# A change to a kernel

A Trainium2 kernel in raw Bass. Each change is traced through the code before it is run; then its result is given, and at the end why.

## The inputs

From the reference program:

~~~python
kernel_name = 'mk_sandwich_d2_jaxref_r8_1a3faf'
~~~

The reference program's inputs, by name, type and shape:

~~~text
L0_attn_x: float32 [1, 2048, 128]
L0_attn_WQ: float32 [128, 128]
L0_attn_WK: float32 [128, 128]
L0_attn_WV: float32 [128, 128]
L0_attn_WO: float32 [128, 128]
L0_ffn_fast_b: float32 [16, 16]
L0_ffn_w_fc: float32 [512, 128]
L0_ffn_w_proj: float32 [128, 512]
L0_ffn_u: float32 [512, 16]
L0_ffn_v: float32 [16, 128]
L0_ffn_gate: float32 []
L1_attn_W_in: float32 [512, 128]
L1_attn_conv_w: float32 [256, 1, 4]
L1_attn_conv_b: float32 [256]
L1_attn_W_x: float32 [96, 256]
L1_attn_W_dt: float32 [256, 64]
L1_attn_b_dt: float32 [256]
L1_attn_A_log: float32 [256, 16]
L1_attn_D_param: float32 [256]
L1_attn_W_out: float32 [128, 256]
L1_ffn_W: float32 [128, 128]
L1_ffn_b: float32 [128]
L1_ffn_lora_down: float32 [4, 100]
L1_ffn_lora_up: float32 [50, 4]
L1_ffn_down_aux: float32 [100, 128]
L1_ffn_up_aux: float32 [128, 50]
~~~

## The kernel

This version passes the check below. Parts that the changes do not touch are left out, as marked.

~~~python
from contextlib import ExitStack
import numpy as np
import concourse.bass as bass
from concourse import mybir
ALU = mybir.AluOpType
ACT = mybir.ActivationFunctionType
AX = mybir.AxisListType
F32 = mybir.dt.float32
BF16 = mybir.dt.bfloat16
I32 = mybir.dt.int32
P = 128
S = 2048
D = 128
HEADS, DK = 16, 8
TILES = S // P
CW = 512
CHUNKS = S // CW
TPC = CW // P
QUADS = HEADS // 4
UNITS = CHUNKS * QUADS
HIDDEN, RANK = 512, 16
HT = HIDDEN // P
DI, NST, DTR, CONV = 256, 16, 64, 4
HALVES = DI // P
# ... lines 25 to 29 left out
SPLIT_Q = (0, 0, 1, 1, 0, 2)
SPLIT_K = (0, 1, 0, 1, 2, 0)
ROWS = ROUND * DK
HALF = 64
NORMS = 8
# ... lines 35 to 37 left out
PAIRS = GROUPS // 2
SUBS = 32 // CPG
def build(nc, a):
    ctx = ExitStack()
    with ctx:
        def sb(name, shape, dt=F32):
            return ctx.enter_context(nc.sbuf_tensor(name, shape, dt))
        def sem(name):
            return ctx.enter_context(nc.semaphore(name))
        banks = ctx.enter_context(nc.psum_tensor("bank", [P, 8, CW], F32))
        bank = [banks[:, i, :] for i in range(8)]
# ... lines 49 to 53 left out
        xn = sb("xn", [P, 2, TPC, D])
        xT = sb("xT", [P, 4 + S])
        xTc = [xT[:, 4 + CW * c:4 + CW * (c + 1)] for c in range(CHUNKS)]
        stats = sb("stats", [P, 2 * TILES, 6])
        moments = sb("moments", [P, NORMS * TILES, 2])
        lnvar = sb("lnvar", [P, NORMS * TILES])
        rstd = sb("rstd", [P, NORMS * TILES])
        nrm = sb("nrm", [P, 2, TPC, D])
        arena_q = sb("arena_q", [P, 8192])
# ... lines 63 to 68 left out
        probs = sb("probs", [P, 3, 4, CW])
# ... lines 70 to 74 left out
        oT = sb("oT", [P, 2, CW])
        resid = oT
        rsum = sb("rsum", [P, 2, TPC, 4])
        attn = sb("attn", [P, 2, TPC, D])
        attnT = sb("attnT", [P, CW])
        sub = xT[:, 4:].rearrange("p (i e) -> p i e", e=D)
        xc = arena_q[:, 0:4096].rearrange("p (h t) -> p h t", h=2)
        sz = arena_q[:, 4096:8192].rearrange("p (h t) -> p h t", h=2)
        delta = arena_k[:, 0:4096].rearrange("p (h t) -> p h t", h=2)
        dxc = arena_k[:, 4096:8192].rearrange("p (h t) -> p h t", h=2)
        ring = arena_v[:, :].rearrange("p (r t) -> p r t", t=CW)
        NB, NH, NHC = 2, 2, 4
        bu_ring = [ring[:, i:i + 2, :] for i in (0, 2)]
        h_ring = [ring[:, i:i + 2, :] for i in (4, 6)]
        hc_ring = [ring[:, i:i + 2, :] for i in (8, 10, 12, 14)]
        flat = parts[:, :, :, :, :].rearrange("p a m s t -> p (a m s t)")
        b_rep = flat[:, 0:2 * S].bitcast(F32)
# ... lines 92 to 98 left out
        ident = sb("ident", [P, P])
        ident_b = sb("ident_b", [P, P], BF16)
        centre = sb("centre", [P, P])
        w_stats, w_mean = sb("w_stats", [P, 2, 6]), sb("w_mean", [P, 2, 2])
        squares = sb("squares", [P, 3 * TILES])
        ones = sb("ones", [P, P])
# ... lines 105 to 107 left out
        sel = sb("sel", [P, SUBS, P])
        head_rows = sb("head_rows", [P, 2, 2, DK], BF16)
        pick = sb("pick", [P, 2, 3, 2, P], BF16)
        k_ones = sb("k_ones", [P, 1])
        gather = sb("gather", [P, SUBS, 32])
        w_qkvo = sb("w_qkvo", [P, 4, D])
        w_fc = probs[:, 0, 0, :].rearrange("p (m e) -> p m e", m=HT)
        w_pj = probs[:, 0, 1, :]
        fb = sb("fb", [RANK, RANK])
        w_u = sb("w_u", [P, HT, RANK])
        w_v = sb("w_v", [RANK, D])
        gate = sb("gate", [P, 1])
        w_in = probs[:, 0, 2, :].rearrange("p (m e) -> p m e", m=4)
        conv_w = sb("conv_w", [P, HALVES, CONV])
        conv_b = sb("conv_b", [P, HALVES])
        w_x = probs[0:96, 0, 3, 0:DI]
# ... lines 124 to 128 left out
        w_out = probs[:, 0, 3, DI:]
        w_l = probs[:, 1, 0, 0:D]
        b_l = sb("b_l", [1, D])
        l_down = sb("l_down", [LR, DDIM])
        l_up = sb("l_up", [UDIM, LR])
        d_aux = probs[0:DDIM, 1, 0, D:2 * D]
        u_aux = probs[:, 1, 0, 2 * D:2 * D + UDIM]
        tern_fc = attn[:, 0, :, :]
        tern_pj = attn[:, 1, :, :].rearrange("p i e -> p (i e)")
        tmp_w = nrm[:, :, :, :].rearrange("p a i e -> p a (i e)")
        scl = sb("scl", [P, 3, HT + 1])
        fcT = sb("fcT", [P, HIDDEN])
        pjT = sb("pjT", [P, HT, D])
        uT = probs[0:RANK, 1, 1, :]
        fbT = probs[0:RANK, 1, 2, 0:RANK]
        q1 = probs[0:RANK, 1, 2, D:2 * D]
        w_tap = probs[:, 2, 0:2, :].rearrange("p a t -> p (a t)").rearrange("p (k h e) -> p k h e", k=CONV, h=HALVES)
        tapT = sb("tapT", [P, CONV, DI])
        zT = sb("zT", [P, DI])
        wxT = sb("wxT", [P, HALVES, 96])
        wdtT = sb("wdtT", [DTR, DI])
        woutT = sb("woutT", [P, HALVES, D])
# ... lines 151 to 153 left out
        ldT = probs[0:DDIM, 1, 2, 16:16 + LR]
        luT = probs[0:LR, 1, 2, 32:32 + UDIM]
# ... lines 156 to 158 left out
        wlT = sb("wlT", [P, D])
# ... lines 160 to 162 left out
        y_a, y_b = probs[:, 0, 0:2, :], probs[:, 0, 2, :]
# ... lines 164 to 168 left out
        eps_col = sb("eps_col", [P, 1])
# ... lines 170 to 178 left out
        def prep_bank(n):
            return bank[6 + n % 2]
# ... lines 181 to 186 left out
        y_ps = bank[6]
        tail_ps = bank[7]
        def mamba_bank(c):
# ... lines 190 to 195 stand in the diff
            c, r = divmod(m, GROUPS)
            hf, r = divmod(r, GROUPS // HALVES)
            return c, hf, r % 4, r // 4
        bc_rows = nc.dram_tensor("bc_rows", (2 * NST, S), F32, kind="Internal").ap()
        scratch = nc.dram_tensor("split_parts", (2, 3, P, S), BF16, kind="Internal").ap()
# ... lines 201 to 207 stand in the diff
        lnvar_of = [sem(f"lnvar{k}") for k in range(8)]
        rstd_of = [sem(f"rstd{k}") for k in range(8)]
        dve_step = sem("dve_step")
        act_step = sem("act_step")
        xn_done = [sem(f"xn_done{k}") for k in range(4)]
        xT_ps = [sem(f"xT_ps{k}") for k in range(4)]
        xT_done = [sem(f"xT_done{k}") for k in range(4)]
        prep_dve, prep_pe, prep_act = sem("prep_dve"), sem("prep_pe"), sem("prep_act")
# ... lines 216 to 221 left out
        scales_done, ternary_done = sem("scales_done"), sem("ternary_done")
# ... lines 223 to 225 left out
        sT_ps, exp_done, pv_done, pv_taken = sem("sT_ps"), sem("exp_done"), sem("pv_done"), sem("pv_taken")
        oT_ps, attn_done, attnT_ps, attnT_done = sem("oT_ps"), sem("attn_done"), sem("attnT_ps"), sem("attnT_done")
        wo_ps, sub_done = sem("wo_ps"), sem("sub_done")
        x1_done, x2_done, x3_done, x4_done = (sem(f"x{i}_done") for i in range(1, 5))
# ... lines 230 to 234 left out
        bt_ps, diag_done, bm_ps, bnd_b_done, bnd_abs, bnd_exp, bnd_done = (sem(n) for n in ("bt_ps", "diag_done", "bm_ps", "bnd_b_done", "bnd_abs", "bnd_exp", "bnd_done"))
        over_done, over_ps, flag_done = sem("over_done"), sem("over_ps"), sem("flag_done")
        delta_ps, dxc_in, decay_done, bu_done, h_done, hc_done, hc_used = (
# ... lines 238 to 244 stand in the diff
        squared = {k: sem(f"squared{k}") for k in (5, 6, 7)}
        nrm_done, x_uncentred = sem("nrm_done"), sem("x_uncentred")
        unit = [(u // QUADS, u % QUADS) for u in range(UNITS)]
        pieces = [[(i, m, g) for g in range(c + 1) for i in range(TPC) for m in range(2)] for c, _ in unit]
        steps = [TPC * (c + 1) for c, _ in unit]
# ... lines 250 to 259 left out
        def piece_keys(v, p):
            i, _, g = pieces[v][p]
            return CW if g < unit[v][0] else P * (i + 1)
        def deal_pieces():
# ... lines 264 to 272 left out
            at, done = [], 0
            for s in range(STEPS):
# ... lines 275 to 279 left out
                at.append(order[done:upto])
                done = upto
            return at
        pieces_at = deal_pieces()
        turn_at = [[FIRST - 1]] + [[v for v in range(FIRST, UNITS) if (v, len(pieces[v]) - 1) in pieces_at[s - 1]]
                                   for s in range(1, STEPS)]
        def halves(s):
# ... lines 287 to 292 stand in the diff
            jobs += [("max", u)] * (u < FIRST - 1)
        for u in range(UNITS):
            for j in range(steps[u]):
                s_ = step_base[u] + j
                for half in halves(s_):
                    jobs += [("piece", piece_base[v] + p) for v, p in half]
# ... lines 299 to 304 stand in the diff
            return slot_banks(job_at[kind, n])
        LAG = 3
        step_unit = [(u, j) for u in range(UNITS) for j in range(steps[u])]
        weigh_at = [[] for _ in range(2 * STEPS + LAG + 2)]
        for s_, (u, j) in enumerate(step_unit):
# ... lines 310 to 316 left out
        Y_AT, YOUT_AT, SQUARE5, NORM5, ADD5, SQUARE6, NORM6 = 2, 4, 4, 5, 5, 7, 8
        XT3_AT, TAKE3_AT, FIN_AT, SQUARE7, NORM7, ADD7 = 9, 9, 10, 11, 12, 12
        SUM_LAG = 3
        Q = CHUNKS * PAIRS
        block = ctx.enter_context(nc.Block())
        @block.sync
        def _(sp):
            xr = a["L0_attn_x"][0].rearrange("(i p) e -> p i e", p=P)
            for c in range(CHUNKS):
                sp.dma_start(x[:, TPC * c:TPC * (c + 1), :], xr[:, TPC * c:TPC * (c + 1), :]).then_inc(x_in[c], 16)
                if c == 0:
                    for n, w in enumerate(("WQ", "WK", "WV", "WO")):
                        sp.dma_start(w_qkvo[:, n, :], a[f"L0_attn_{w}"]).then_inc(wqkv_in, 16)
            def pad_keys():
                sp.wait_ge(consts, PADS_SET)
# ... lines 332 to 358 left out
            def stack_q(c):
                for par in range(2):
                    for t in range(ROUND):
                        src = scratch[0, SPLIT_Q[t]].rearrange("(hp par d) t -> par d hp t", par=2, d=DK)[par]
                        row = HALF * par + DK * t
                        sp.dma_start(qs[row:row + DK, c % 2, :, :], src[:, :, CW * c:CW * (c + 1)]).then_inc(stacked[c], 16)
            def stack_k(c):
                for par in range(2):
                    for t in range(ROUND):
                        src = scratch[1, SPLIT_K[t]].rearrange("(hp par d) t -> par d hp t", par=2, d=DK)[par]
# ... lines 369 to 378 left out
            sp.wait_ge(parts_stored[1], 32)
            stack_q(1)
            stack_k(1)
            for u, (c, quad) in enumerate(unit):
                if u in (4, 6):
                    store_parts(u // 2)
                    sp.wait_ge(parts_stored[u // 2], 32)
                    stack_k(u // 2)
                for c2 in range(2, CHUNKS):
                    if u in next(t for t in turn_at[step_base[QUADS * (c2 - 1)]:] if t)[:1]:
                        sp.wait_ge(sT_ps, 4 * step_base[QUADS * (c2 - 1)])
                        stack_q(c2)
                sp.wait_ge(maxT_done, u + 1)
# ... lines 392 to 395 left out
            for c in range(CHUNKS):
                t = slice(CW * c, CW * (c + 1))
                sp.wait_ge(dtl_done, c + 1)
                sp.dma_start(bc_rows[:, t], dtl[DTR:96, c % 2, :]).then_inc(bc_kept, 16)
                sp.wait_ge(bc_kept, 16 * (c + 1))
                for k, dst in enumerate((b_rep, c_rep)):
# ... lines 402 to 411 stand in the diff
                ins.then_inc(consts, 1)
                pool.wait_ge(consts, n)
            chained(nc.gpsimd.memset(ident[:], 1.0), 1)
            chained(nc.gpsimd.affine_select(out=ident[:], in_=ident[:], compare_op=ALU.is_equal, fill=0.0, base=0,
                                            pattern=[[-1, P]], channel_multiplier=1), 2)
            nc.gpsimd.memset(ones[:], 1.0).then_inc(consts, 1)
            nc.gpsimd.memset(xT[:, 0:4], 0.0).then_inc(consts, 1)
            nc.gpsimd.tensor_copy(ident_b[:], ident[:]).then_inc(consts, 1)
            nc.gpsimd.tensor_scalar(centre[:], ident[:], 1.0 / D, None, ALU.subtract).then_inc(consts, 1)
# ... lines 421 to 483 left out
            for u, (c, quad) in enumerate(unit):
# ... lines 485 to 490 left out
                for j in range(TPC * c, steps[u]):
                    s_ = step_base[u] + j
                    q0 = P * (j - TPC * c)
                    for m in range(2):
                        pool.wait_ge(exp_done, 4 * s_ + 2 * m + 2)
                        now = probs[:, s_ % 3, 2 * m:2 * m + 2, q0:q0 + P]
# ... lines 497 to 515 left out
            def gate_y(c, hf):
                now = sz[:, hf, CW * c:CW * (c + 1)]
# ... lines 518 to 520 left out
                pool.wait_ge(y_clip, n)
                nc.gpsimd.tensor_tensor(now, y_a[:, hf, :], now, ALU.mult).then_inc(y_done, 1)
            def add_normed(c, n, done):
                xs = x[:, TPC * c:TPC * (c + 1), :]
                pool.wait_ge(nrm_done, n)
                nc.gpsimd.tensor_tensor(xs, xs, nrm[:, 0, :, :], ALU.add).then_inc(done, 1)
            def weigh_states(q):
                t = slice(CW * (q // PAIRS), CW * (q // PAIRS + 1))
                pool.wait_ge(h_done, 2 * (q + 1))
                if q >= NHC:
                    pool.wait_ge(hc_used, 2 * (q - NHC + 1))
                c_of_t = c_rep[:, t].rearrange("p (a t) -> p a t", a=1).to_broadcast([P, 2, CW])
                nc.gpsimd.tensor_tensor(hc_ring[q % NHC], h_ring[q % NH], c_of_t, ALU.mult).then_inc(hc_done, 1)
            clip_input(0)
            for q in range(Q):
# ... lines 536 to 540 left out
                if q + 1 < Q:
# ... lines 542 to 544 left out
                if i == Y_AT + PAIRS // HALVES:
                    gate_y(c, 0)
                if c and i == ADD5:
# ... lines 548 to 557 stand in the diff
            def transposed_chunk(k, c, src, dst):
                for i in range(TPC):
                    ins = tr(dst[:, P * i:P * (i + 1)], src[:, c % 2, i, :], ident[:, :])
                ins.then_inc(xT_ps[k], 1)
            def first_transpose(c):
                pe.wait_ge(xn_done[0], c + 1)
                if c:
                    pe.wait_ge(xT_done[0], c)
                transposed_chunk(0, c, xn, bank[0])
            def qkv(c):
                pe.wait_ge(xT_done[0], c + 1)
# ... lines 569 to 576 left out
                mm(q_bank(c, 0), w_qkvo[:, 0, :], xTc[c], start=True, stop=True).then_inc(qkv_ps, 1)
                mm(q_bank(c, 1), w_qkvo[:, 1, :], xTc[c], start=True, stop=True).then_inc(qkv_ps, 1)
# ... lines 579 to 604 left out
            def slot(n):
                if n < 2:
                    pe.wait_ge(stack_dve, 4)
                else:
                    pe.wait_ge(prep_act, n - 1)
                return prep_bank(n)
# ... lines 611 to 635 left out
            ins.then_inc(prep_pe, 1)
            first_transpose(3)
            for g in range(2):
# ... lines 639 to 645 left out
                ins.then_inc(prep_pe, 1)
            qkv(3)
            b6 = slot(6)
            mm(b6[0:RANK, 0:D], fbT[:, :], w_v[:, :], start=True, stop=True)
            mm(b6[0:LR, P:2 * P], ldT[:, :], d_aux[:, :], start=True, stop=True,
               skip_group_check=True).then_inc(prep_pe, 1)
            b7 = slot(7)
            pe.wait_ge(prep_act, 7)
            mm(b7[0:UDIM, 0:D], luT[:, :], r1[:, :], start=True, stop=True).then_inc(prep_pe, 1)
            b8 = slot(8)
# ... lines 656 to 675 stand in the diff
            pe.wait_ge(prep_act, PREP_SLOTS)
            pe.wait_ge(consts, VALUES_SET)
            pe.wait_ge(pads, 32)
            pe.wait_ge(stack_act, 4)
            pe.wait_ge(stack_dve, 4)
            def slot_free(kind, n):
                k = job_at[kind, n]
                if k >= 2:
                    kind, n = jobs[k - 2]
                    if kind == "piece":
                        pe.wait_ge(scores_max, n + 1)
                    elif kind == "max":
# ... lines 688 to 693 stand in the diff
                c, quad = unit[v]
                i, m, g = pieces[v][p]
                gp = piece_base[v] + p
                if p == 0 and quad == 0 and c:
                    pe.wait_ge(stacked[c], 16 * 4 * ROUND)
                slot_free("piece", gp)
                b = job_banks("piece", gp)
# ... lines 701 to 723 left out
            def weigh(u, j, part):
# ... lines 725 to 735 left out
                for n in range(4):
                    ins = mm(pv_ps[32 * n:32 * n + 32, lo:hi], vaug[:, j, 4 * quad + n, :],
                             probs[:, s % 3, n, lo:hi], start=(j == 0 and part == 0),
                             stop=(j == steps[u] - 1 and part == 1), tile_position=(0, 32 * n),
                             skip_group_check=True)
                if part == 1:
                    ins.then_inc(pv_done, 1)
            def turn_max(v):
# ... lines 744 to 746 left out
                for i in range(TPC):
                    ins = tr(m16[0:12, P * i:P * (i + 1)], maxparts[:, v % 2, i, :, :].rearrange("p n s -> p (n s)"),
                             ident_b[:, :])
                ins.then_inc(maxT_ps, 1)
            def turn_out(u):
                pe.wait_ge(pv_taken, u + 1)
                slot_free("out", u)
                b = job_banks("out", u)
# ... lines 755 to 760 stand in the diff
                slot_free("project", c)
                b = job_banks("project", c)
                for i in range(TPC):
                    ins = tr(b[:, 0, P * i:P * (i + 1)], attn[:, c % 2, i, :], ident[:, :])
# ... lines 765 to 770 left out
            def up_transpose(c, dst):
                pe.wait_ge(xn_done[1], c + 1)
# ... lines 773 to 778 left out
            for u in range(UNITS):
                pe.wait_ge(max_rows[u % 2], 64 * (u // 2 + 1))
                for j in range(steps[u]):
# ... lines 782 to 790 left out
                    if s_ == EARLY[1] + 4:
                        up_transpose(0, job_banks("project", CHUNKS - 1)[:, 1, :])
                    if j == 2 and u:
# ... lines 794 to 799 stand in the diff
            def up(c, part=range(HT)):
                pe.wait_ge(xT_done[1], c + 1)
                for m in part:
                    if HT * c + m >= 2:
                        pe.wait_ge(relu_done, HT * c + m - 1)
                    mm(bank[1 + m % 2], fcT[:, P * m:P * (m + 1)], xTc[c], start=True, stop=True).then_inc(fc_ps, 1)
            def down(c):
                pe.wait_ge(relu2_done, HT * (c + 1))
                if c:
                    pe.wait_ge(x2_done, c)
                if c >= 2:
                    pe.wait_ge(xT_done[2], c)
# ... lines 812 to 816 left out
            def in_projection(c):
                pe.wait_ge(xT_done[2], c + 1)
# ... lines 819 to 862 left out
            def spread(dst, src, m):
                c, hf, blk, sub = group_of(m)
                rows = slice(32 * blk, 32 * blk + 32)
                return mm(dst, sel[rows, sub, :], src[rows, hf, CW * c:CW * (c + 1)], start=True, stop=True,
                          tile_position=(32 * blk, 0))
# ... lines 868 to 894 left out
            def sum_states(q):
                if q % (PAIRS // HALVES) == 0 and q:
                    pe.wait_ge(y_sum, q // (PAIRS // HALVES))
                if q % (PAIRS // HALVES) == 0:
                    c, hf, _, _ = group_of(2 * q)
                    pe.wait_ge(d_ready, HALVES)
                    mm(y_ps, d_diag[:, hf, :], xc[:, hf, CW * c:CW * (c + 1)], start=True, stop=True)
                pe.wait_ge(hc_done, q + 2)
                for m in range(2 * q, 2 * q + 4):
                    _, _, blk, sub = group_of(m)
                    mm(y_ps[32 * blk:32 * blk + 32, :], gather[:, sub, :], hc_ring[m // 2 % NHC][:, m % 2, :],
                       start=False, stop=(sub == SUBS - 1), tile_position=(0, 32 * blk),
                       skip_group_check=True).then_inc(hc_used, 1)
            def out_projection(c):
                if c:
                    pe.wait_ge(nrm_done, 2 * c)
                for hf in range(HALVES):
                    pe.wait_ge(y_done, 2 * c + hf + 1)
                    for i in range(TPC):
                        t1 = CW * c + P * i
                        ins = mm(tail_ps[:, P * i:P * (i + 1)], sz[:, hf, t1:t1 + P], woutT[:, hf, :],
                                 start=(i == 0 and hf == 0), stop=(hf == HALVES - 1), skip_group_check=True)
                ins.then_inc(yout_ps, 1)
            def last_transpose(c):
                pe.wait_ge(xn_done[3], c + 1)
                transposed_chunk(3, c, xn, tail_ps)
            def last_linear(c):
                pe.wait_ge(xT_done[3], c + 1)
                mm(tail_ps, ones[0:1, :], b_l[:, :].rearrange("p (a e) -> p a e", a=1).to_broadcast([1, TPC, D]),
                   start=True, stop=True)
                for i in range(TPC):
                    ins = mm(tail_ps[:, P * i:P * (i + 1)], xTc[c][:, P * i:P * (i + 1)], wlT[:, :],
                             start=False, stop=True, skip_group_check=True)
                ins.then_inc(fin_ps, 1)
# ... lines 929 to 962 left out
            mm(tail_ps[0:1, 0:1], over[:, :], ones[:, 0:1], start=True, stop=True).then_inc(over_ps, 1)
            pe.wait_ge(flag_done, 1)
            pe.wait_ge(bnd_b_done, 2 * CHUNKS)
            for q in range(Q):
                c, i = divmod(q, PAIRS)
                if q + 1 < Q:
                    spread_both(q + 1)
                if q >= SUM_LAG and q % 2 == 1:
                    sum_states(q - SUM_LAG)
                if c and i == YOUT_AT:
                    out_projection(c - 1)
                if c and i == XT3_AT:
# ... lines 975 to 984 stand in the diff
            def ln_rstd(k, c):
                t = TILES * k + TPC * c
                act.wait_ge(moments_of[k], c + 1)
                f(lnvar[:, t:t + TPC], moments[:, t:t + TPC, 1], ACT.Ln, bias=eps_col[:, 0:1]).then_inc(lnvar_of[k], 1)
                act.wait_ge(lnvar_of[k], c + 1)
                f(rstd[:, t:t + TPC], lnvar[:, t:t + TPC], ACT.Exp, scale=-0.5).then_inc(rstd_of[k], 1)
            def take_xT(k, c, src):
                act.wait_ge(xT_ps[k], c + 1)
                f(xTc[c], src, ACT.Copy).then_inc(xT_done[k], 1)
            def square_tiles(k, c, tile_of):
# ... lines 995 to 997 left out
                ins.then_inc(squared[k], 1)
            def tail_tile(i):
                return tail_ps[:, P * i:P * (i + 1)]
            def square_rstd(k, c):
                t = TILES * k + TPC * c
                n = TILES * (k - 5) + TPC * c
                act.wait_ge(squared[k], c + 1)
                f(lnvar[:, t:t + TPC], squares[:, n:n + TPC], ACT.Ln, bias=eps_col[:, 0:1],
                  scale=1.0 / D).then_inc(lnvar_of[k], 1)
                act.wait_ge(lnvar_of[k], c + 1)
                f(rstd[:, t:t + TPC], lnvar[:, t:t + TPC], ACT.Exp, scale=-0.5).then_inc(rstd_of[k], 1)
                act.wait_ge(rstd_of[k], c + 1)
            def finish_on_act(c, i):
                if i == SQUARE5:
                    act.wait_ge(yout_ps, c + 1)
# ... lines 1013 to 1020 stand in the diff
                        r = TILES * 5 + TPC * c + t
                        ins = f(nrm[:, 0, t, :], tail_tile(t), ACT.Copy, scale=rstd[:, r:r + 1])
                    ins.then_inc(nrm_done, 1)
                if i == SQUARE6:
                    act.wait_ge(x3_done, c + 1)
                    square_tiles(6, c, lambda t: x[:, TPC * c + t, :])
                if i == NORM6:
                    square_rstd(6, c)
                    if c >= 2:
                        act.wait_ge(xT_ps[3], c - 1)
                    for t in range(TPC):
                        r = TILES * 6 + TPC * c + t
                        ins = f(xn[:, c % 2, t, :], x[:, TPC * c + t, :], ACT.Copy, scale=rstd[:, r:r + 1])
                    ins.then_inc(xn_done[3], 1)
                if i == TAKE3_AT:
                    take_xT(3, c, tail_ps)
                if i == SQUARE7:
                    act.wait_ge(fin_ps, c + 1)
# ... lines 1039 to 1046 stand in the diff
                        ins = f(nrm[:, 0, t, :], tail_tile(t), ACT.Identity, scale=rstd[:, r:r + 1],
                                bias=moments[:, TPC * c + t, 0:1])
                    ins.then_inc(nrm_done, 1)
# ... lines 1050 to 1058 left out
            def high_parts(c):
# ... lines 1060 to 1063 left out
                for m in range(2):
                    act.wait_ge(qkv_ps, 3 * c + m + 1)
                    f(parts[:, c % 2, m, 0, :], q_bank(c, m), ACT.Copy).then_inc(hi_done, 1)
            def take_values(c):
                act.wait_ge(qkv_ps, 3 * c + 3)
                f(vaug[:, TPC * c:TPC * (c + 1), :, 0:DK],
                  bank[3].rearrange("p (i h d) -> p i h d", i=TPC, h=HEADS), ACT.Copy).then_inc(v_taken, 1)
# ... lines 1071 to 1074 left out
            def take_stack(m):
                for v in range(2):
                    act.wait_ge(stack_ps, 4 * m + 2 * v + 1)
                    if m == 0:
                        ins = f(stack_to(m, v, 0), banks[:, 1:3, :], ACT.Copy)
                    else:
                        ins = f(stack_to(m, v, 0), banks[:, 1:3, :], ACT.Identity, bias=k_ones[:, 0:1])
                    ins.then_inc(stack_act, 1)
            def took(ins):
                ins.then_inc(prep_act, 1)
# ... lines 1085 to 1109 left out
            act.wait_ge(prep_pe, 3)
# ... lines 1111 to 1115 left out
            act.wait_ge(prep_pe, 4)
# ... lines 1117 to 1122 left out
            for g in range(2):
                act.wait_ge(prep_pe, 5 + g)
# ... lines 1125 to 1127 left out
            act.wait_ge(prep_pe, 7)
            f(q1[:, :], prep_bank(6)[0:RANK, 0:D], ACT.Copy, scale=gate[0:RANK, 0:1])
            took(f(r1[:, :], prep_bank(6)[0:LR, P:2 * P], ACT.Copy))
            act.wait_ge(prep_pe, 8)
            took(f(r2[:, :], prep_bank(7)[0:UDIM, 0:D], ACT.Copy))
# ... lines 1133 to 1142 stand in the diff
                    act.wait_ge(max_rows[u % 2], 64 * (u // 2))
                f(maxT[:, u % 2, :], job_banks("max", u)[:, 0, :].bitcast(BF16)[0:12, 0:CW],
                  ACT.Copy).then_inc(maxT_done, 1)
            def take_out(u):
# ... lines 1147 to 1149 left out
                f(oT[:, u % 2, :], pv_ps, ACT.Copy).then_inc(pv_taken, 1)
            def take_projection(c):
# ... lines 1152 to 1155 left out
                f(attnT[:, :], b[:, 0, :], ACT.Copy).then_inc(attnT_done, 1)
                act.wait_ge(wo_ps, c + 1)
                f(sub[:, TPC * c:TPC * (c + 1), :].rearrange("p i e -> p (i e)"), b[:, 1, :],
                  ACT.Copy).then_inc(sub_done, 1)
            for u in range(FIRST - 1):
                take_max(u)
            for u, (c, _) in enumerate(unit):
                for j in range(steps[u]):
                    s_ = step_base[u] + j
                    q0 = max(0, P * (j - TPC * c))
                    for n in range(4):
# ... lines 1167 to 1169 left out
                        f(probs[:, s_ % 3, n, q0:CW], st_bank[(4 * s_ + n) % 3][:, q0:CW],
                          ACT.Exp, scale=DK ** -0.5).then_inc(exp_done, 1)
                        if n == 1 and j == 1 and u:
                            take_out(u - 1)
                    for v in turn_at[s_]:
# ... lines 1175 to 1180 stand in the diff
            take_out(UNITS - 1)
            for k in range(ROUNDS):
                if in_round(k, 0):
                    for m in range(HT):
                        act.wait_ge(fc_ps, HT * k + m + 1)
                        if k:
                            act.wait_ge(relu2_done, HT * (k - 1) + m + 1)
                        f(relu[:, m, :], bank[1 + m % 2], ACT.Relu).then_inc(relu_done, 1)
# ... lines 1189 to 1201 left out
                if in_round(k, 3):
                    c = k - 3
                    for hf in range(HALVES):
# ... lines 1205 to 1208 left out
                        f(bnd_a[:, hf, :], delta[:, hf, CW * c:CW * (c + 1)], ACT.Exp,
                          scale=a_max[:, hf:hf + 1]).then_inc(bnd_exp, 1)
# ... lines 1211 to 1242 left out
            def decay(q):
                for m in (2 * q, 2 * q + 1):
                    c, hf, blk, sub = group_of(m)
                    g = GROUPS // HALVES * hf + SUBS * blk + sub
                    act.wait_ge(delta_ps, m + 1)
                    f(decay_bank(m), decay_bank(m), ACT.Exp, scale=neg_ag[:, g:g + 1]).then_inc(decay_done, 1)
            def keep_last(q):
# ... lines 1250 to 1253 left out
                f(carry[:, r:r + 2], h_ring[q % NH][:, :, CW - 1], ACT.Copy).then_inc(carry_done, 1)
            def take_y(c, hf):
                act.wait_ge(hc_used, GROUPS * c + GROUPS // HALVES * (hf + 1))
                if c:
                    act.wait_ge(y_done, 2 * c + hf - 1)
                f(y_a[:, hf, :], y_ps, ACT.Copy).then_inc(y_sum, 1)
            decay(0)
            for q in range(Q):
                c, i = divmod(q, PAIRS)
                if q + 1 < Q:
# ... lines 1264 to 1266 left out
                if i == Y_AT + PAIRS // HALVES:
                    take_y(c, 0)
                if c:
# ... lines 1270 to 1277 stand in the diff
            step = [0]
            def chained(ins):
                ins.then_inc(dve_step, 1)
                step[0] += 1
                dve.wait_ge(dve_step, step[0])
            def ln_stats(k, c, tile_of):
                t = TILES * k + TPC * c
# ... lines 1285 to 1291 left out
            def normalised(k, c, tile_of, out):
                t = TILES * k + TPC * c
                dve.wait_ge(rstd_of[k], c + 1)
# ... lines 1295 to 1308 left out
            def post_norm(k, c, tile_of, done):
                t = TILES * k + TPC * c
                dve.wait_ge(rstd_of[k], c + 1)
                for i in range(TPC):
                    xs = x[:, TPC * c + i, :]
# ... lines 1314 to 1333 left out
            def take_stack(m):
                for v_ in range(2):
                    dve.wait_ge(stack_ps, 4 * m + 2 * v_ + 2)
                    if m == 0:
                        ins = v.tensor_copy(stack_to(m, v_, 1), banks[:, 6:8, :])
                    else:
                        ins = v.tensor_scalar(stack_to(m, v_, 1), banks[:, 6:8, :], k_ones[:, 0:1], None, ALU.add)
                    ins.then_inc(stack_dve, 1)
            def weight_scales():
# ... lines 1343 to 1347 left out
                v.tensor_scalar(scl[:, 0, :], scl[:, 1, :], -0.5, None, ALU.mult).then_inc(scales_done, 1)
# ... lines 1349 to 1355 left out
            first_stats(3)
            pre_norm(0, 0, 2)
# ... lines 1358 to 1366 stand in the diff
                    ins = v.tensor_scalar(w_tap[:, k, hf, :], w_in[:, hf, :], conv_w[:, hf, k:k + 1], None, ALU.mult)
            ins.then_inc(prep_dve, 1)
# ... lines 1369 to 1372 left out
            dve.wait_ge(prep_act, 2)
# ... lines 1374 to 1378 left out
            def piece_max(w_, p):
                c, _ = unit[w_]
# ... lines 1381 to 1528 left out
            v.tensor_copy(over_i[:, :], tail_ps[0:1, 0:1]).then_inc(flag_done, 1)
            dve.wait_ge(flag_done, 1)
            sure = dve.value_load(over_i[0:1, 0:1])
            def ready_for_scan(m):
                q = m // 2
                dve.wait_ge(clip_done, q + 1)
                dve.wait_ge(decay_done, m + 1)
                if q >= NH:
                    dve.wait_ge(hc_done, q - NH + 1)
# ... lines 1538 to 1563 stand in the diff
                    if 2 <= q + 1 < Q:
                        scan_input(q + 1)
                    for m in (2 * q, 2 * q + 1):
# ... lines 1567 to 1579 stand in the diff
            def clipped_scan(m):
                h, dec, bu = h_ring[m // 2 % NH][:, m % 2, :], decay_bank(m), bu_ring[m // 2 % NB][:, m % 2, :]
                dve.drain()
# ... lines 1583 to 1616 left out
~~~

## The check

Each version is built for the chip and then run in the instruction-level simulator with its race detector on. The run must end, and the outputs must be finite and agree with the reference within bounds. A version can fail by a data race, a semaphore race, a deadlock, NaN or inf, wrong values, a read of memory that it has not written, or a refusal by the build. The simulator fills memory that was never written with NaN and refuses most reads of bytes that still belong to an earlier tile.

## Change 1, to the kernel above

~~~diff
--- before.py
+++ after.py
@@ -190,6 +190,11 @@
             return bank[3] if c else bank[7]
         def bmax_bank(c):
             return bank[1] if c < CHUNKS - 1 else bank[6]
+        LAST, PART = CHUNKS - 1, TPC // 2
+        def part_tiles(g):
+            return [(i, TPC * LAST + i) for i in range(PART * g, PART * (g + 1))]
+        def part_bank(k, g):
+            return bank[2 * k + g]
         def decay_bank(m):
             return bank[2 + m % 4]
         def group_of(m):
@@ -201,7 +206,7 @@
         x_in = [sem(f"x_in{c}") for c in range(CHUNKS)]
         wqkv_in, weights_in = sem("wqkv_in"), sem("weights_in")
         N_WEIGHTS = 22
-        PREP_SLOTS = 11
+        PREP_SLOTS = 9
         consts = sem("consts")
         stats_of = [sem(f"stats{k}") for k in range(8)]
         moments_of = [sem(f"moments{k}") for k in range(8)]
@@ -238,7 +243,7 @@
             sem(n) for n in ("delta_ps", "dxc_in", "decay_done", "bu_done", "h_done", "hc_done", "hc_used"))
         y_done, yout_ps, fin_ps, stored = (sem(n) for n in ("y_done", "yout_ps", "fin_ps", "stored"))
         clip_done, carry_set, carry_done, y_sum, y_clip = (sem(n) for n in ("clip_done", "carry_set", "carry_done", "y_sum", "y_clip"))
-        d_ready = sem("d_ready")
+        d_ready, last_weighed = sem("d_ready"), sem("last_weighed")
         eps_set, pool_step = sem("eps_set"), sem("pool_step")
         masked = sem("masked")
         w_stat, w_centred, x_centred = sem("w_stat"), sem("w_centred"), sem("x_centred")
@@ -287,6 +292,7 @@
             todo = pieces_at[s]
             n = (len(todo) + 1 - s % 2) // 2
             return todo[:n], todo[n:]
+        PREP_AT = ((1, 1), (2, 1))
         jobs = []
         for u in range(FIRST):
             jobs += [("piece", piece_base[u] + p) for p in range(len(pieces[u]))]
@@ -299,6 +305,7 @@
                 jobs += [("max", v) for v in turn_at[s_]]
                 jobs += [("out", u - 1)] * (j == 2 and u > 0)
                 jobs += [("project", u // QUADS - 1)] * (j == 3 and u > 0 and u % QUADS == 0)
+                jobs += [("prep", n) for n, at in enumerate(PREP_AT) if at == (u, j)]
         jobs += [("out", UNITS - 1), ("project", CHUNKS - 1)]
         job_at = {job: k for k, job in enumerate(jobs)}
         def job_banks(kind, n):
@@ -402,10 +409,14 @@
                     rows = bc_rows[NST * k:NST * (k + 1), t].rearrange("(a n) t -> a n t", a=1)
                     sp.dma_start(dst[:, t], rows.to_broadcast([CPG, NST, CW])).then_inc(bc_in[c], 16)
             outr = a["out"][0].rearrange("(i p) e -> p i e", p=P)
-            for c in range(CHUNKS):
+            for c in range(LAST):
                 sp.wait_ge(x4_done, c + 1)
                 sp.dma_start(outr[:, TPC * c:TPC * (c + 1), :], x[:, TPC * c:TPC * (c + 1), :]).then_inc(stored, 16)
-            sp.wait_ge(stored, 16 * CHUNKS)
+            for g in range(2):
+                t = TPC * LAST + PART * g
+                sp.wait_ge(x4_done, LAST + g + 1)
+                sp.dma_start(outr[:, t:t + PART, :], x[:, t:t + PART, :]).then_inc(stored, 16)
+            sp.wait_ge(stored, 16 * (LAST + 2))
         @block.gpsimd
         def _(pool):
             def chained(ins, n):
@@ -548,10 +559,11 @@
                     add_normed(c - 1, 2 * (c - 1) + 1, x3_done)
                 if c and i == ADD7:
                     add_normed(c - 1, 2 * (c - 1) + 2, x4_done)
-            pool.wait_ge(xn_done[3], CHUNKS)
-            for i in range(S // P - TPC, S // P):
-                ins = nc.gpsimd.tensor_scalar(x[:, i, :], x[:, i, :], moments[:, i, 0:1], None, ALU.add)
-            ins.then_inc(x_uncentred, 1)
+            for g in range(2):
+                pool.wait_ge(xn_done[3], LAST + g + 1)
+                for _, n in part_tiles(g):
+                    ins = nc.gpsimd.tensor_scalar(x[:, n, :], x[:, n, :], moments[:, n, 0:1], None, ALU.add)
+                ins.then_inc(x_uncentred, 1)
         @block.tensor
         def _(pe):
             mm, tr = pe.matmul, pe.transpose
@@ -656,20 +668,6 @@
             pe.wait_ge(prep_act, 8)
             mm(b8[:, 0:D], w_l[:, :], centre[:, :], start=True, stop=False)
             mm(b8[:, 0:D], r2[:, :], uaT[:, :], start=False, stop=True).then_inc(prep_pe, 1)
-            b9 = slot(9)
-            pe.wait_ge(ternary_done, 1)
-            for m in range(HT):
-                ins = mm(b9[:, P * m:P * (m + 1)], tern_pj[:, P * m:P * (m + 1)], centre[:, :], start=(m == 0),
-                         stop=(m == HT - 1), skip_group_check=True)
-            ins.then_inc(prep_pe, 1)
-            b10 = slot(10)
-            pe.wait_ge(ternary_done, 2)
-            for m in range(HT):
-                mm(b10[:, P * m:P * (m + 1)], tern_fc[:, m, :], ident[:, :], start=(m == 0), stop=False,
-                   skip_group_check=True)
-                ins = mm(b10[:, P * m:P * (m + 1)], q1[:, :], uT[:, P * m:P * (m + 1)], start=False,
-                         stop=(m == HT - 1), skip_group_check=True)
-            ins.then_inc(prep_pe, 1)
             pe.wait_ge(xT_done[0], CHUNKS)
             pe.wait_ge(parts_done, 2 * CHUNKS)
             pe.wait_ge(v_taken, CHUNKS)
@@ -688,6 +686,8 @@
                         pe.wait_ge(maxT_done, n + 1)
                     elif kind == "out":
                         pe.wait_ge(attn_done, n + 1)
+                    elif kind == "prep":
+                        pe.wait_ge(prep_act, PREP_SLOTS + n + 1)
                     else:
                         pe.wait_ge(sub_done, n + 1)
             def scores(v, p):
@@ -755,6 +755,20 @@
                 for i in range(TPC):
                     ins = tr(b[:, 0, P * i:P * (i + 1)], oT[:, u % 2, P * i:P * (i + 1)], ident[:, :])
                 ins.then_inc(oT_ps, 1)
+            def prepare(n):
+                pe.wait_ge(ternary_done, n + 1)
+                slot_free("prep", n)
+                b = job_banks("prep", n)[:, 0, :]
+                for m in range(HT):
+                    cols = slice(P * m, P * (m + 1))
+                    if n == 0:
+                        ins = mm(b[:, cols], tern_pj[:, cols], centre[:, :], start=(m == 0), stop=(m == HT - 1),
+                                 skip_group_check=True)
+                    else:
+                        mm(b[:, cols], tern_fc[:, m, :], ident[:, :], start=(m == 0), stop=False, skip_group_check=True)
+                        ins = mm(b[:, cols], q1[:, :], uT[:, cols], start=False, stop=(m == HT - 1),
+                                 skip_group_check=True)
+                ins.then_inc(prep_pe, 1)
             def project_out(c):
                 pe.wait_ge(attn_done, QUADS * (c + 1))
                 pe.wait_ge(w_centred, 1)
@@ -794,6 +808,9 @@
                         turn_out(u - 1)
                     if j == 3 and u and u % QUADS == 0:
                         project_out(u // QUADS - 1)
+                    for n, at in enumerate(PREP_AT):
+                        if at == (u, j):
+                            prepare(n)
             for parts_left in weigh_at[2 * STEPS:]:
                 for part in parts_left:
                     weigh(*part)
@@ -975,10 +992,42 @@
                     last_transpose(c - 1)
                 if c and i == FIN_AT:
                     last_linear(c - 1)
-            sum_states(Q - 2)
-            out_projection(CHUNKS - 1)
-            last_transpose(CHUNKS - 1)
-            last_linear(CHUNKS - 1)
+            def last_sums(q):
+                if q < Q - 1:
+                    pe.wait_ge(hc_done, Q - 1)
+                else:
+                    pe.wait_ge(last_weighed, 1)
+                for m in range(2 * q, 2 * q + 2):
+                    _, _, blk, sub = group_of(m)
+                    mm(y_ps[32 * blk:32 * blk + 32, :], gather[:, sub, :], hc_ring[m // 2 % NHC][:, m % 2, :],
+                       start=False, stop=True, tile_position=(0, 32 * blk),
+                       skip_group_check=True).then_inc(hc_used, 1)
+            def last_projection(hf, tiles):
+                for i, n in tiles:
+                    ins = mm(part_bank(0, i // PART)[:, P * i:P * (i + 1)], sz[:, hf, P * n:P * (n + 1)], woutT[:, hf, :],
+                             start=(i % PART == 0 and hf == 0), stop=(hf == HALVES - 1), skip_group_check=True)
+                return ins
+            last_sums(Q - 2)
+            last_sums(Q - 1)
+            pe.wait_ge(y_done, 2 * LAST + 1)
+            last_projection(0, part_tiles(0) + part_tiles(1))
+            for g in range(2):
+                mm(part_bank(2, g)[:, CW // 2 * g:CW // 2 * (g + 1)], ones[0:1, :],
+                   b_l[:, :].rearrange("p (a e) -> p a e", a=1).to_broadcast([1, PART, D]), start=True, stop=True)
+            for g in range(2):
+                pe.wait_ge(y_done, 2 * LAST + g + 2)
+                last_projection(1, part_tiles(g)).then_inc(yout_ps, 1)
+            for g in range(2):
+                pe.wait_ge(xn_done[3], LAST + g + 1)
+                for i, _ in part_tiles(g):
+                    ins = tr(part_bank(1, g)[:, P * i:P * (i + 1)], xn[:, LAST % 2, i, :], ident[:, :])
+                ins.then_inc(xT_ps[3], 1)
+            for g in range(2):
+                pe.wait_ge(xT_done[3], LAST + g + 1)
+                for i, _ in part_tiles(g):
+                    ins = mm(part_bank(2, g)[:, P * i:P * (i + 1)], xTc[LAST][:, P * i:P * (i + 1)], wlT[:, :],
+                             start=False, stop=True, skip_group_check=True)
+                ins.then_inc(fin_ps, 1)
         @block.scalar
         def _(act):
             f = nc.scalar.activation
@@ -1013,8 +1062,6 @@
                     square_tiles(5, c, tail_tile)
                 if i == NORM5:
                     square_rstd(5, c)
-                    if c == CHUNKS - 1:
-                        return
                     if c:
                         act.wait_ge(x4_done, c)
                     for t in range(TPC):
@@ -1039,8 +1086,6 @@
                     square_tiles(7, c, tail_tile)
                 if i == NORM7:
                     square_rstd(7, c)
-                    if c == CHUNKS - 1:
-                        return
                     act.wait_ge(x3_done, c + 1)
                     for t in range(TPC):
                         r = TILES * 7 + TPC * c + t
@@ -1133,10 +1178,10 @@
             middle_parts(3)
             act.wait_ge(prep_pe, 9)
             took(f(wlT[:, :], prep_bank(8)[:, 0:D], ACT.Copy))
-            act.wait_ge(prep_pe, 10)
-            took(f(pjT[:, :, :].rearrange("p m e -> p (m e)"), prep_bank(9), ACT.Copy))
-            act.wait_ge(prep_pe, 11)
-            took(f(fcT[:, :], prep_bank(10), ACT.Copy))
+            def take_prep(n):
+                act.wait_ge(prep_pe, PREP_SLOTS + n + 1)
+                dst = fcT[:, :] if n else pjT[:, :, :].rearrange("p m e -> p (m e)")
+                took(f(dst, job_banks("prep", n)[:, 0, :], ACT.Copy))
             def take_max(u):
                 act.wait_ge(maxT_ps, u + 1)
                 if u >= 2:
@@ -1175,6 +1220,9 @@
                         take_max(v)
                     if j == 3 and u and u % QUADS == 0:
                         take_projection(u // QUADS - 1)
+                    for n, at in enumerate(PREP_AT):
+                        if at == (u, j):
+                            take_prep(n)
                     if s_ in EARLY:
                         for c2 in range(CHUNKS - 1):
                             ln_rstd(1 + EARLY.index(s_), c2)
@@ -1270,8 +1318,27 @@
                     finish_on_act(c - 1, i)
                 if c < CHUNKS - 1:
                     keep_last(q)
-            for i in range(SQUARE5, NORM7 + 1):
-                finish_on_act(CHUNKS - 1, i)
+            def last_rstd(k, g, tile_of):
+                for i, n in part_tiles(g):
+                    s = TILES * (k - 5) + n
+                    ins = f(nrm[:, 1, i, :], tile_of(i, n), ACT.Square, accum_out=squares[:, s:s + 1])
+                ins.then_inc(squared[k], 1)
+                n = part_tiles(g)[0][1]
+                s, t = TILES * (k - 5) + n, TILES * k + n
+                act.wait_ge(squared[k], LAST + g + 1)
+                f(lnvar[:, t:t + PART], squares[:, s:s + PART], ACT.Ln, bias=eps_col[:, 0:1],
+                  scale=1.0 / D).then_inc(lnvar_of[k], 1)
+                act.wait_ge(lnvar_of[k], LAST + g + 1)
+                f(rstd[:, t:t + PART], lnvar[:, t:t + PART], ACT.Exp, scale=-0.5).then_inc(rstd_of[k], 1)
+            for g in range(2):
+                act.wait_ge(yout_ps, LAST + g + 1)
+                last_rstd(5, g, lambda i, n: part_bank(0, g)[:, P * i:P * (i + 1)])
+            for g in range(2):
+                act.wait_ge(x3_done, LAST + g + 1)
+                last_rstd(6, g, lambda i, n: x[:, n, :])
+            for g in range(2):
+                act.wait_ge(fin_ps, LAST + g + 1)
+                last_rstd(7, g, lambda i, n: part_bank(2, g)[:, P * i:P * (i + 1)])
         @block.vector
         def _(dve):
             v = nc.vector
@@ -1358,9 +1425,9 @@
             dve.wait_ge(consts, HEAD_ROWS_SET + 4)
             take_stack(0)
             residual(1)
-            take_stack(1)
             dve.wait_ge(weights_in, 16 * N_WEIGHTS)
             weight_scales()
+            take_stack(1)
             low_parts(1)
             for k in range(CONV):
                 for hf in range(HALVES):
@@ -1538,26 +1605,45 @@
                     dve.wait_ge(carry_done, min(q - NH + 1, Q - PAIRS))
             def start_of(m):
                 return carry[:, m % GROUPS:m % GROUPS + 1]
-            def last_clip():
+            def last_gate():
                 dve.wait_ge(hc_used, GROUPS * CHUNKS)
-                v.tensor_scalar(y_b, y_ps, 50.0, -50.0, ALU.min, ALU.max).then_inc(y_clip, 1)
-            def last_gate():
-                now = sz[:, 1, CW * (CHUNKS - 1):]
-                dve.wait_ge(y_clip, 2 * CHUNKS)
-                v.tensor_tensor(now, y_b, now, ALU.mult).then_inc(y_done, 1)
+                for g in range(2):
+                    t = slice(CW // 2 * g, CW // 2 * (g + 1))
+                    now = sz[:, 1, CW * LAST + t.start:CW * LAST + t.stop]
+                    v.tensor_scalar(y_b[:, t], y_ps[:, t], 50.0, -50.0, ALU.min, ALU.max).then_inc(y_clip, 1)
+                    dve.wait_ge(y_clip, 2 * LAST + 1 + g + 1)
+                    v.tensor_tensor(now, y_b[:, t], now, ALU.mult).then_inc(y_done, 1)
             def last_weigh():
                 q = Q - 1
                 dve.wait_ge(h_done, 2 * Q)
                 dve.wait_ge(hc_used, 2 * (q - NHC + 1))
                 c_of_t = c_rep[:, S - CW:].rearrange("p (a t) -> p a t", a=1).to_broadcast([P, 2, CW])
-                v.tensor_tensor(hc_ring[q % NHC], h_ring[q % NH], c_of_t, ALU.mult).then_inc(hc_done, 1)
-            def last_add(k, done):
-                for i in range(TPC):
-                    n = TILES * k + S // P - TPC + i
-                    xs = x[:, S // P - TPC + i, :]
-                    ins = v.scalar_tensor_tensor(xs, tail_ps[:, P * i:P * (i + 1)], rstd[:, n:n + 1], xs,
+                v.tensor_tensor(hc_ring[q % NHC], h_ring[q % NH], c_of_t, ALU.mult).then_inc(last_weighed, 1)
+            def last_add(k, g, src, done):
+                for i, n in part_tiles(g):
+                    r = TILES * k + n
+                    ins = v.scalar_tensor_tensor(x[:, n, :], src[:, P * i:P * (i + 1)], rstd[:, r:r + 1], x[:, n, :],
                                                  ALU.mult, ALU.add)
                 ins.then_inc(done, 1)
+            def last_chunk():
+                last_gate()
+                for g in range(2):
+                    dve.wait_ge(rstd_of[5], LAST + g + 1)
+                    last_add(5, g, part_bank(0, g), x3_done)
+                for g in range(2):
+                    dve.wait_ge(rstd_of[6], LAST + g + 1)
+                    for i, n in part_tiles(g):
+                        r = TILES * 6 + n
+                        ins = v.tensor_scalar(xn[:, LAST % 2, i, :], x[:, n, :], rstd[:, r:r + 1], None, ALU.mult)
+                    ins.then_inc(xn_done[3], 1)
+                for g in range(2):
+                    t = slice(CW // 2 * g, CW // 2 * (g + 1))
+                    dve.wait_ge(xT_ps[3], LAST + g + 1)
+                    v.tensor_copy(xTc[LAST][:, t], part_bank(1, g)[:, t]).then_inc(xT_done[3], 1)
+                for g in range(2):
+                    dve.wait_ge(rstd_of[7], LAST + g + 1)
+                    dve.wait_ge(x_uncentred, g + 1)
+                    last_add(7, g, part_bank(2, g), x4_done)
             def steps_of_scan(scan):
                 for q in range(Q):
                     c, i = divmod(q, PAIRS)
@@ -1567,13 +1653,7 @@
                         ready_for_scan(m)
                         scan(m)
                 last_weigh()
-                last_clip()
-                last_gate()
-                dve.wait_ge(rstd_of[5], CHUNKS)
-                last_add(5, x3_done)
-                dve.wait_ge(rstd_of[7], CHUNKS)
-                dve.wait_ge(x_uncentred, 1)
-                last_add(7, x4_done)
+                last_chunk()
             def plain_scan(m):
                 v.tensor_tensor_scan(h_ring[m // 2 % NH][:, m % 2, :], decay_bank(m), bu_ring[m // 2 % NB][:, m % 2, :],
                                      start_of(m), ALU.mult, ALU.add).then_inc(h_done, 1)
~~~

### Trace

1. Hunks in order.
- `part_tiles(g)` gives tiles 12,13 / 14,15. `part_bank(k, g)` gives banks 0,1 / 2,3 / 4,5.
- `PREP_SLOTS` goes from 11 to 9.
- New semaphore `last_weighed`.
- `PREP_AT = ((1,1),(2,1))`, and jobs `("prep", n)`.
- Sync stores the last chunk as two halves on `x4_done` 4 and 5, and `stored` ends at 80.
- Pool adds the mean back per half, `x_uncentred` 1 and 2.
- PE: slots 9 and 10 leave the preparation. `slot_free` gains a "prep" case. `prepare(n)` is called inside the attention loop.
- PE tail: `last_sums`, `last_projection`, and halved transposes and linears.
- ACT: two early returns and two prep copies go; `take_prep` and `last_rstd` come in.
- DVE: `take_stack(1)` moves after `weight_scales()`; `last_gate`, `last_weigh` and `last_add` are altered, `last_clip` goes and `last_chunk` comes in.

2. Stores. Pool increments `x4_done` for chunks 0..2 (value 3) and DVE adds 4 and 5. Sync waits 4 and 5. Increments are 3 + 2 stores, 16 * 5 = 80 = `16 * (LAST + 2)`. The count closes.

3. Final sums. Does `hc_done` still reach what is awaited? `last_sums(Q - 2)` waits `Q - 1`, pool's share with the DVE one removed. `last_sums(Q - 1)` waits `last_weighed` 1, which DVE raises after `h_done, 2 * Q`. Each of the four matmuls raises `hc_used`, so DVE's wait for `GROUPS * CHUNKS` is met.

4. Banks 0 to 5 in the tail. `decay_bank` uses 2..5, read by the scans. PE writes banks 0..5 only after `last_weighed`, which follows every scan (`h_done` 2Q) and so the inputs those scans consumed. In `last_projection`, `start` falls on i=0 in bank 0 and i=2 in bank 1. The neighbouring tile finds its bits clear and overwrites, and hf=1 adds. The bias matmul opens banks 4 and 5 over 256 columns, and later matmuls add. ACT squaring bank 0 while PE writes bank 1 uses different banks, so they do not collide.

5. Tail counts. `y_done`: 7 from pool, 8 and 9 from DVE; PE waits 7, 8, 9. `y_clip` waits are `2 * LAST + 1 + g + 1` = 8, 9. `yout_ps`, `fin_ps`, `xT_ps[3]`, `xT_done[3]` and `xn_done[3]` each stand at 3 and are awaited at 4 and 5. `xn[:, 1]` was last read by PE for chunk 1; ACT took that result before raising `rstd_of[6]` for the last chunk, on which DVE waits. Pool's in-place add on `x` follows DVE's `xn_done[3]`, and DVE's final add waits `x_uncentred, g + 1`. Closed.

6. ACT tail. `last_rstd` dumps into `nrm[:, 1, i, :]`; `add_normed` reads `nrm[:, 0]`. Columns `TILES * (k - 5) + n` stay inside `3 * TILES`: the largest is 32 + 15 = 47. Legal.

7. `prepare(0)` at u=1, j=1, step s = 4 + 1 = 5. It reads `tern_pj = attn[:, 1, :, :]` and `centre`. Is `attn[:, 1]` overwritten yet? `project_out` reads `attn[:, c % 2, i, :]`, so half 1 belongs to chunk 1, units 4..7. Their results come later, so `tern_pj` survives. ACT copies at the same (1,1) with `prep_pe` at 10, and `slot_free` for the bank's next user waits `prep_act` 10. The counts fit 9 + n + 1.

8. `prepare(1)` at u=2, j=1, step s = 8 + 1 = 9. It reads `tern_fc = attn[:, 0, :, :]`, `q1` and `uT`. The removed code read them before the first score.

9. Who writes those bytes between preparation and step 9? `uT = probs[0:RANK, 1, 1, :]` and `q1 = probs[0:RANK, 1, 2, D:2 * D]`. ACT's loop runs `f(probs[:, s_ % 3, n, q0:CW], ...ACT.Exp...)` for n in 0..3.
- s=1 (u=0, j=1): slot 1, columns 128..511. This already covers all of `q1` and three quarters of `uT`.
- s=4 (u=1, j=0): slot 1, columns 0..511. `uT` is gone entirely.
- s=7 (u=1, j=3): slot 1, columns 384..511 again.
So at step 9 both names hold attention weights.

10. Could a wait keep the exps behind `prepare(1)`? ACT reaches `take_prep(1)` in its own loop at (2,1), after its exps for steps 0..9. PE needs only `pe.wait_ge(prep_act, PREP_SLOTS)` = 9 before scores. A hidden ACT wait for the eleventh prep before step 1 would block ACT from the exps that PE needs to reach (2,1). None shows in the printed loop, and lines 1167 to 1169 are left out.

11. `tern_fc` too. `turn_out(0)` runs at u=1, j=2 (step 6), and unit 0 is (chunk 0, quad 0), so its normalised output belongs in `attn[:, 0]`. The DVE write itself lies in left-out lines, but `slot_free` for "out" waits `attn_done, n + 1` and `project_out` reads that half. Unit 0's output therefore probably replaces 32 columns of each tile of `tern_fc` before step 9.

12. Race, or ordered wrong data? The step-7 exps precede PE's step 9, since scores share three `st_bank` banks with the exps. The next exp into slot 1 is at step 10, after ACT's `take_prep(1)` has waited `prep_pe` 11. Pool's masking of slot 1 at step 7 touches columns 384..511 of `uT`. With the weighing three half-steps behind, it looks complete by step 9, though lines 725 to 735 are left out. The damage itself needs no timing: PE reads overwritten bytes on every schedule.

13. Are the values finite? Probabilities and attention outputs are written and finite, so NaN is not expected. `fcT` becomes `tern_fc` plus a product of two blocks of probabilities. `up` multiplies by it for all four chunks, and the normalised MLP branch then enters the residual at full size.

14. The DVE move. `take_stack(1)` after `weight_scales()` changes order only; PE waits `stack_dve` 4 before its preparation slots, and DVE's scales wait on `weights_in`, a DMA. No cycle is visible.

15. Weighing. The tail's counts and banks hold. The fault met first is in `prepare(1)`: `uT` and `q1` live in probability slot 1, overwritten from step 1, and `tern_fc` shares chunk 0's attention output. It is certain and finite, and mostly ordered by existing waits. A race report on the mask or the attention half is possible but less likely. The forecast is wrong values.

Verdict before the run: it gives wrong values (chance of passing: 4 in 100).

### Result

The version failed with a data race.

~~~text
RaceCondition: Single-core race (core 0)
WRITE(probs) without proper synchronization with prior op READ(probs) which is Pool instruction #53, but this WRITE is only synchronized with Pool instructions through #34.
Prior Instruction I-392 :  PL TensorScalarPtr out=[dt.float32@nrm_set+512:[[1024, 128], [1, 128]]] in=[dt.float32@probs_set:[[6144, 128], [1, 128]], dt.float32@scl_set:[[15, 128], [1, 1]]] op0=AluOpType.is_lt reverse0=False op1=AluOpType.bypass reverse1=False apply_transpose=False is_tensor_scalar_addr=False is_scalar_tensor_tensor=False is_tensor_tensor_scan=False negate_second_output=False 
Current Instruction I-6991 : ACT Activation wait:S[sT_ps]>=1 out=[dt.float32@probs_set:[[6144, 128], [1, 512]]] in=[dt.float32@bank_set:[[4096, 128], [1, 512]], 0, 0.3535533905932738, 0] func=ActivationFunctionType.Exp  update:S[exp_done]++1
~~~

## Trying a fix

ACT's exp I-6991 writes `probs` slot 0, columns 0 to 511. Pool's I-392, Pool instruction #53, reads columns 0 to 127 there, the first tile of `w_fc`. The exp is ordered only behind Pool #34. Before the change, PE waited `ternary_done` 1 and 2 for slots 9 and 10, and ACT took `prep_pe` 11 before any exp. `PREP_AT = ((1, 1), (2, 1))` moved both waits behind the first exps. Steps 8, 9 and 11 name the matching loss of `uT`, `q1` and `tern_fc`. Both products must finish before step 0's exp. At the end of step 0 they would deadlock, since three `st_bank` banks likely hold its fourth score. Between the opening pieces and the step loop they stay out of the preparation.

~~~diff
--- before.py
+++ after.py
@@ -293,9 +293,9 @@
             n = (len(todo) + 1 - s % 2) // 2
             return todo[:n], todo[n:]
-        PREP_AT = ((1, 1), (2, 1))
         jobs = []
         for u in range(FIRST):
             jobs += [("piece", piece_base[u] + p) for p in range(len(pieces[u]))]
             jobs += [("max", u)] * (u < FIRST - 1)
+        jobs += [("prep", n) for n in range(2)]
         for u in range(UNITS):
             for j in range(steps[u]):
@@ -306,5 +306,4 @@
                 jobs += [("out", u - 1)] * (j == 2 and u > 0)
                 jobs += [("project", u // QUADS - 1)] * (j == 3 and u > 0 and u % QUADS == 0)
-                jobs += [("prep", n) for n, at in enumerate(PREP_AT) if at == (u, j)]
         jobs += [("out", UNITS - 1), ("project", CHUNKS - 1)]
         job_at = {job: k for k, job in enumerate(jobs)}
@@ -791,4 +790,6 @@
                 if u < FIRST - 1:
                     turn_max(u)
+            for n in range(2):
+                prepare(n)
             for u in range(UNITS):
                 pe.wait_ge(max_rows[u % 2], 64 * (u // 2 + 1))
@@ -809,7 +810,4 @@
                     if j == 3 and u and u % QUADS == 0:
                         project_out(u // QUADS - 1)
-                    for n, at in enumerate(PREP_AT):
-                        if at == (u, j):
-                            prepare(n)
             for parts_left in weigh_at[2 * STEPS:]:
                 for part in parts_left:
@@ -1205,4 +1203,6 @@
             for u in range(FIRST - 1):
                 take_max(u)
+            for n in range(2):
+                take_prep(n)
             for u, (c, _) in enumerate(unit):
                 for j in range(steps[u]):
@@ -1221,7 +1221,4 @@
                     if j == 3 and u and u % QUADS == 0:
                         take_projection(u // QUADS - 1)
-                    for n, at in enumerate(PREP_AT):
-                        if at == (u, j):
-                            take_prep(n)
                     if s_ in EARLY:
                         for c2 in range(CHUNKS - 1):
~~~

ACT now waits `prep_pe` 10 and 11 before every exp, and PE raises them behind `ternary_done` 1 and 2, so slots 0 and 1 and `attn` keep their operands. Two adjacent jobs leave the parity of all later job banks as it was, and their successors wait `prep_act` 10 and 11. The risks are the left-out opening loop of PE, which must emit its jobs in the listed order, and a fault in the halved tail that the early race hid. Chance of passing: 77 in 100.

The patched version passed the check.

The pass confirms that finishing both products before step 0 removes the race; the patched version was not run on a chip. It cures the fault, and the loss of `uT`, `q1` and `tern_fc` with it. It gives up the preparation at (1, 1) and (2, 1), and the exps wait again. "Both products must finish before step 0's exp" was stricter than the fault requires. Pool's reads of slot 0 must end before that exp, and `prepare(1)` must read `uT` and `q1` before step 1's exps. `prepare(0)` reads `tern_pj` in `attn[:, 1]`, which step 7 shows still intact at (1, 1), so it needed no such place. The deadlock and PE's opening loop were guesses at left-out lines. "Steps 8, 9 and 11 name the matching loss": step 8 names only the reads.

## Why change 1 failed

The deciding rule, from the message, is that a write must be synchronised with earlier reads of the same bytes. Before the change, PE's waits on `ternary_done` and ACT's waits for `prep_pe` 10 and 11 protected Pool's inputs as well as PE's, if Pool raises `ternary_done` after its reads of `w_fc`, as the name and the patch's pass suggest; those lines are left out.

A chip could be harmed too: the Trainium skill's architecture overview calls unsynchronised concurrent access to the same memory a real hazard. A late Pool read would ternarise attention weights. Not run.

The trace in hindsight. Step 8 stopped short. It said, correctly, that the removed code read `tern_fc`, `q1` and `uT` before the first score, but did not follow the removed `pe.wait_ge(ternary_done, 1)` and `pe.wait_ge(ternary_done, 2)`. Steps 9 to 12 then looked at what PE's `prepare` reads, and not at whether Pool had finished with its own inputs before the exps.

The printed alias `w_fc = probs[:, 0, 0, :]`, the step-0 write to `probs[:, s_ % 3, n, q0:CW]`, and the remaining gate `pe.wait_ge(prep_act, PREP_SLOTS)` with 9 pointed to the unguarded overlap. Pool's read of `w_fc` is in left-out lines, so the printed code alone did not prove it; the message supplies it.

Step 15 was therefore false in saying that the fault met first is in `prepare(1)`: the race is met at step 0. It ranked wrong values first, and its race candidates, the mask and the attention half, were not the reported pair. Its own finding follows from the code: exps at steps 1 and 4 overwrite `q1` and `uT` before step 9. No run shows it alone, since the failing run stopped at step 0. The patched version removes it by running `prepare(1)` before the step loop.

To carry over. When work that waits on another engine's semaphore is moved later, list everything that wait also protected, including the producer's own staging inputs, and check each alias of those bytes against the first write that now comes before the wait.
